# A change to a kernel

A Trainium2 kernel in raw Bass. Each change is traced through the code before it is run; then its result is given, and at the end why.

## The inputs

From the reference program:

~~~python
kernel_name = 'mk_hybrid_d1_jaxref_r8_1e54bb'
~~~

The reference program's inputs, by name, type and shape:

~~~text
L0_attn_a_x: float32 [4, 512, 128]
L0_attn_a_c_attn_w: float32 [384, 128]
L0_attn_a_c_attn_b: float32 [384]
L0_attn_a_q2l_w: float32 [32, 8]
L0_attn_a_q2l_b: float32 [32]
L0_attn_a_kv2l_w: float32 [32, 8]
L0_attn_a_kv2l_b: float32 [32]
L0_attn_a_l2o_w: float32 [8, 32]
L0_attn_a_l2o_b: float32 [8]
L0_attn_a_wqk_w: float32 [32, 32]
L0_attn_a_wqk_b: float32 [32]
L0_attn_a_cproj_w: float32 [128, 128]
L0_attn_a_cproj_b: float32 [128]
L0_attn_b_w_qkv: float32 [3, 16, 8, 128]
L0_attn_b_w_o: float32 [128, 128]
L0_ffn_Wq: float32 [128, 128]
L0_ffn_Wk: float32 [128, 128]
L0_ffn_Wv: float32 [128, 128]
L0_ffn_Wo: float32 [128, 128]
L0_ffn_bo: float32 [128]
L0_ffn_Wr: float32 [128, 8]
L0_ffn_We1: float32 [8, 128, 512]
L0_ffn_be1: float32 [8, 512]
L0_ffn_We2: float32 [8, 512, 128]
L0_ffn_be2: float32 [8, 128]
L0_ffn_ln1_g: float32 [128]
L0_ffn_ln1_b: float32 [128]
L0_ffn_ln2_g: float32 [128]
L0_ffn_ln2_b: float32 [128]
~~~

## The kernel

This version passes the check below. Parts that the changes do not touch are left out, as marked.

~~~python
from contextlib import ExitStack
import numpy as np
import concourse.bass as bass
from concourse import mybir
from concourse.alu_op_type import AluOpType as ALU
ACT = mybir.ActivationFunctionType
AX = mybir.AxisListType
F32 = mybir.dt.float32
F32R = mybir.dt.float32r
BF16 = mybir.dt.bfloat16
U32 = mybir.dt.uint32
P = 128
T = 512
QT = T // P
H = 16
HD = 8
LAT = 32
GH = 4
NG = H // GH
E = 8
FC = 4
NEG = -1e30
LAYERS = ("latent", "ffn", "causal", "ffn")
M_ROW = 24
LEAD, GRAIN, SWITCH = 10000, 1, 500
SOON = {}
M_ROW_LAT = 96
def constants():
    cols, at, n = [], {}, 0
    def put(name, a):
        nonlocal n
        full = np.zeros((P, a.shape[1]), np.float32)
        full[: a.shape[0]] = a
        cols.append(full)
        at[name] = (n, n + a.shape[1])
        n += a.shape[1]
    eye = np.eye(P, dtype=np.float32)
    i = np.arange(P)
    put("ident", eye)
    put("mask_qk", np.where(i[None, :] > i[:, None], np.float32(NEG), np.float32(0)))
    put("mask_kq", np.where(i[:, None] > i[None, :], np.float32(NEG), np.float32(0)))
    exponent = np.arange(0, LAT, 2, dtype=np.float32) / np.float32(LAT)
    inv = (np.float32(1.0) / np.power(np.float32(10000.0), exponent)).astype(np.float32)
    freqs = np.outer(np.arange(T, dtype=np.float32), inv).astype(np.float32)
    cos = np.repeat(np.cos(freqs), 2, axis=1).T.astype(np.float32)
    sin = np.repeat(np.sin(freqs), 2, axis=1).T.astype(np.float32)
    put("cos_sin", np.concatenate([cos, sin, cos, sin]))
    put("own_head", (i[:, None] // HD == np.arange(H)[None, :]).astype(np.float32))
    i32 = np.eye(LAT, dtype=np.float32)
    rot_t = np.zeros((LAT, LAT), np.float32)
    for k in range(0, LAT, 2):
        rot_t[k + 1, k] = -1.0
        rot_t[k, k + 1] = 1.0
    put("sum3", np.tile(np.concatenate([i32, i32, i32, np.zeros_like(i32)], 1), (4, 1)))
    s = i % 32
    put("q_low", ((s >= 8) & (s < 16)).astype(np.float32)[:, None])
    put("k_low", ((s >= 16) & (s < 24)).astype(np.float32)[:, None])
    put("k_one", ((s == M_ROW) | (s == M_ROW + 1)).astype(np.float32)[:, None])
    put("lq_low", ((i >= 32) & (i < 64)).astype(np.float32)[:, None])
    put("lk_low", ((i >= 64) & (i < 96)).astype(np.float32)[:, None])
    put("lk_one", np.stack([(i - M_ROW_LAT) // 2 == j for j in range(GH)], 1).astype(np.float32))
    put("zero", np.zeros((P, 1), np.float32))
    put("expert", np.tile(np.arange(E, dtype=np.float32)[None], (P, 1)))
    put("neg_half", np.full((P, QT), -0.5, np.float32))
    put("eye_rot", np.concatenate([i32, rot_t], 1))
    put("eye_rot2", np.concatenate([i32, rot_t, i32, rot_t], 1))
    put("eye4", np.tile(i32, (1, 4)))
    return np.concatenate(cols, 1), at
CONST, CONST_AT = constants()
PASS, TURN, ROWS = 216, 430, 880
LATENCY = {"pe": 200, "dve": 180, "act": 220, "pool": 160}
SPREAD = 4 * 480
TABLE = 1300
def sequence_tasks(s):
    t = {}
    def add(eng, name, ns, *before):
        t[eng, name] = (ns, [b for b in before if b is not None])
    for L, kind in enumerate(LAYERS):
        def span(n):
            return PASS * n // QT + (60 if kind != "ffn" else 0)
        here = (s, L)
        last = [("dve", ("end", s, L - 1))] if L else []
        add("dve", ("norm", *here), 1240, *last)
        add("pool", ("norm", *here), 1300, ("dve", ("norm", *here)))
        add("dve", ("apply", *here), 1030, ("pool", ("norm", *here)))
        add("pe", ("yT", *here), TURN, ("dve", ("apply", *here)))
        add("act", ("yT", *here), 480, ("pe", ("yT", *here)))
        add("pe", ("v", *here), ROWS, ("act", ("yT", *here)))
        add("act", ("v", *here), 480, ("pe", ("v", *here)))
        for g in range(NG):
# ... lines 91 to 131 left out
            for kt in reversed(range(QT)):
# ... lines 133 to 137 left out
                    order = ("pe", name)
                name = ("av", s, L, g, kt)
                prev = ("pe", ("av", s, L, g, kt + 1)) if kt < QT - 1 else \
                    ("act", ("av", s, L, g - 1, 0)) if g else None
                add("pe", name, 4 * PASS * w // QT + 60, ("act", ("v", *here)), ("act", ("st", s, L, g, kt, GH - 1)), prev)
            add("act", ("av", s, L, g, 0), 480, ("pe", ("av", s, L, g, 0)), ("pe", ("oT", s, L, g - 1)) if g else None)
            add("pe", ("oT", s, L, g), TURN, ("act", ("av", s, L, g, 0)))
# ... lines 145 to 151 left out
                add("pool", ("zero", *here), 3500, ("pe", ("cT", *here)))
            add("dve", ("end", *here), 0, ("dve", ("wo", *here)))
            continue
        add("dve", ("wo", *here), 2700, ("pe", ("wo", *here)))
        add("pool", ("wo", *here), 1300, ("dve", ("wo", *here)))
        add("dve", ("z", *here), 2500, ("pool", ("wo", *here)))
        add("pe", ("zT", *here), TURN, ("dve", ("z", *here)))
        add("act", ("zT", *here), 480, ("pe", ("zT", *here)))
# ... lines 160 to 167 left out
        add("pe", ("gT", *here), TURN, ("dve", ("gate", *here)))
        add("act", ("gT", *here), 480, ("pe", ("gT", *here)))
        add("pe", ("be2", *here), ROWS, ("act", ("gT", *here)))
        for e in range(E):
            for ch in range(FC):
                h = ("h", s, L, e, ch)
                k = FC * e + ch - 1
                add("pe", h, 3 * PASS, ("dve", ("split", *here)), ("pe", ("h", s, L, k // FC, k % FC)) if k >= 0 else None)
                add("act", h, 575, ("pe", h), ("act", ("h", s, L, k // FC, k % FC)) if k >= 0 else None)
            o = ("o", s, L, e)
            add("pe", o, 16 * PASS, ("act", h), ("pe", ("o", s, L, e - 1)) if e else None)
            add("dve", o, 1060 if e else 610, ("pe", o), ("dve", ("gate", *here)))
        add("dve", ("be2", *here), 2700, ("pe", ("be2", *here)), ("dve", o))
        add("pool", ("be2", *here), 1300, ("dve", ("be2", *here)))
        add("dve", ("end", *here), 3250, ("pool", ("be2", *here)))
    return t
class Plan:
    RINGS = {"misc": ("pq", "pk", "m1q", "m1k", "m2q", "m2k", "mT", "oT", "wo", "rt", "be2"),
             "scores": ("st", "h", "yT", "v", "cT", "zT", "gT"), "smax": ("max", "o")}
    COUNTED = {"values": ("pe", ("av",)), "copies": ("act", ("av",)), "parts": ("act", ("pq", "pk", "m2q", "m2k")),
               "stats": ("dve", ("norm", "wo", "be2")), "applied": ("dve", ("apply",)),
               "folds": ("dve", ("fold",)), "shifts": ("act", ("mT",)), "spreads": ("act", ("spread",)), "zs": ("dve", ("z",)), "z_highs": ("act", ("split",)), "z_lows": ("dve", ("split",)),
               "routes": ("dve", ("rt",)), "tops": ("dve", ("top",)), "gates": ("dve", ("gate",)),
               "exps": ("act", ("rt", "top"))}
    BANKS = 6
    SLOTS = 3
    def __init__(self, lead=LEAD, grain=GRAIN, switch=SWITCH, soon=SOON):
        tasks = {}
        for s in range(2):
            tasks.update(sequence_tasks(s))
        ns, before = tasks["dve", ("norm", 1, 0)]
        tasks["dve", ("norm", 1, 0)] = (ns, before + [("dve", ("oT", 0, 0, NG - 1))])
        ns, before = tasks["act", ("spread", 1, 1, 0)]
        tasks["act", ("spread", 1, 1, 0)] = (ns, before + [("pool", ("zero", 1, 0))])
        reader = {"misc": "dve", "scores": "act", "smax": "dve"}
        for (eng, name), (ns, before) in list(tasks.items()):
# ... lines 204 to 207 left out
        after = {k: [] for k in tasks}
        for k, (_, before) in tasks.items():
# ... lines 210 to 220 left out
        self.order = {"pe": [], "dve": [], "act": [], "pool": []}
        self.n = {r: {} for r in (*self.RINGS, *self.COUNTED)}
        self.n_read = {r: {} for r in self.RINGS}
        self.slot, self.before, self.bank, self.bank_before = {}, {}, {}, {}
        end, clock = {}, dict.fromkeys(self.order, 0)
        banks, filled = [(0, n) for n in range(self.BANKS)], {}
        table, last = "exp", None
# ... lines 228 to 230 left out
        while ready:
            best = None
            for k in ready:
                eng, name = k
                what = name[0]
                start = max([clock[eng]] + [end[x] + LATENCY[x[0]] for x in tasks[k][1]])
                ring = next((r for r, members in self.RINGS.items() if what in members), None)
                if ring and eng == "pe":
                    if not banks:
                        continue
                    start = max(start, min(banks)[0])
# ... lines 242 to 244 left out
                        if ("dve", before[0]) not in end:
                            continue
                        start = max(start, end["dve", before[0]] + LATENCY["dve"])
                done = sum(x[0] in ("norm", "wo", "be2") for x in self.order["pool"])
                if eng == "pool" and what in ("norm", "wo", "be2") and \
                        list(self.n["stats"])[done:done + 1] != [name]:
                    continue
                if eng == "pe" and what in ("st", "h") and name[-1] == 0:
# ... lines 253 to 258 left out
                if eng == "pe" and what in ("st", "h") and last not in (what, None):
                    wait += switch
                key = (wait // grain, -rank[k] - (lead if name[1] == 0 else 0) - soon.get(what, 0))
                if best is None or key < best[0]:
                    best = (key, k, start, ring)
            assert best, "the tasks wait for each other"
            _, k, start, ring = best
            eng, name = k
            what = name[0]
            ready.remove(k)
# ... lines 269 to 273 left out
                last = what
            if ring and eng == "pe":
                self.add(ring, name)
                banks.sort()
                self.bank[name] = banks.pop(0)[1]
                self.bank_before[name] = filled.get(self.bank[name])
                filled[self.bank[name]] = (ring, name)
            if ring and eng == reader[ring]:
                self.n_read[ring][name] = len(self.n_read[ring])
            if k == ("dve", name) and what == "split":
                banks.append((end[k] + LATENCY[eng], self.bank["zT", *name[1:]]))
            elif ring and eng == reader[ring] and what != "zT":
                banks.append((end[k] + LATENCY[eng], self.bank[name]))
# ... lines 287 to 306 left out
    def add(self, ring, name):
        self.n[ring][name] = len(self.n[ring])
    def count(self, ring, *name):
        return self.n[ring][name] + 1
    def read(self, ring, *name):
        return self.n_read[ring][name] + 1
PLAN = Plan()
def hybrid_kernel(nc, x, wa, ba, q2l, q2lb, kv2l, kv2lb, l2o, l2ob, wqk, wqkb, cproj, cprojb,
                  wqkv, wo_b, wq, wk, wv, wo, bo, wr, we1, be1, we2, be2, g1, b1, g2, b2, const, out):
    with ExitStack() as ctx:
        def sb(name, shape, dt=F32):
            return ctx.enter_context(nc.sbuf_tensor(name, shape, dt))
        def sem(name):
            return ctx.enter_context(nc.semaphore(name))
        ps = ctx.enter_context(nc.psum_tensor("ps", [P, 8, T], F32))
        O_BANK = (Plan.BANKS, Plan.BANKS + 1)
        cst = sb("cst", [P, CONST.shape[1]])
        ident_bf = sb("ident_bf", [P, P], BF16)
        mask_bf = sb("mask_bf", [P, 2, P], BF16)
# ... lines 326 to 343 left out
        ys = sb("ys", [P, 2, QT, P])
        turned = sb("turned", [P, 2, T])
        va = sb("va", [P, 2, QT, H, 2 * HD])
        os_ = sb("os_", [P, 2, T])
        ctxs = sb("ctxs", [P, 2, QT, P])
        gates = sb("gates", [P, 2, QT, E])
# ... lines 350 to 360 left out
        tmp, cprojT, bcast = ctxs[:, 0], ys[:, 0, 0, :], ys[:, 0, 1:3, :]
        rden = sb("rden", [P, QT, GH])
        st6 = sb("st6", [P, QT, 6])
        vare = sb("vare", [P, QT])
        mv = sb("mv", [P, 2, QT, 2])
        rstd = sb("rstd", [P, 2, QT])
        lg = sb("lg", [P, 2, 5, QT, E])
# ... lines 368 to 373 left out
        def c(name):
            a, b = CONST_AT[name]
            return cst[:, a:b]
        loaded = sem("loaded")
        loaded_small = sem("loaded_small")
# ... lines 379 to 382 left out
        prep_dve = sem("prep_dve")
        with nc.Block() as block:
            n_loads = {loaded: 0, loaded_small: 0, loaded_late: 0}
            def load(queue, dst, src, signal):
                n_loads[signal] += 16
                queue.dma_start(dst, src, allow_slow_non_contiguous=True).then_inc(signal, 16)
            @block.sync
            def _(sp):
                def every_partition(a, n, p=P):
                    return a.rearrange("(o n) -> o n", o=1).broadcast_to([p, n])
                load(sp, cst[:], const, loaded)
                load(sp, raw[:, 0:3, :], wa.rearrange("(s o) d -> o s d", s=3), loaded)
                load(sp, raw[:, 3, :], cproj, loaded)
                load(sp, raw[:, 4:7, :], wqkv.rearrange("s h k m -> (h k) s m"), loaded)
                load(sp, raw[:, 7, :], wo_b, loaded)
                load(sp, small[0:LAT, 4:12], q2l, loaded)
                load(sp, small[0:LAT, 12:20], kv2l, loaded)
                load(sp, small[0:LAT, 24:32], l2o.rearrange("o l -> l o"), loaded)
                load(sp, raw[:, 8, :], wq, loaded)
                load(sp, bcast[:, 0, :], wk, loaded)
                load(sp, small[0:LAT, 32:64], wqk.rearrange("o l -> l o"), loaded)
                load(sp, rows[:, 5, :], every_partition(cprojb, P), loaded)
                sp.dma_start(we1_raw, we1.rearrange("e d f -> d e f")).then_inc(we1_in, 16)
                load(sp, w_v[:, 1, :], wv, loaded_late)
                load(sp, w_o[:, 1, :], wo, loaded_late)
                for r, a in enumerate((bo, g1, b1, g2, b2)):
                    load(sp, rows[:, r, :], every_partition(a, P), loaded_late)
                load(sp, wr_sb[:], wr, loaded_late)
                load(sp, be1_sb[:], be1.rearrange("e (c p) -> p (e c)", p=P), loaded_late)
                load(sp, be2_sb[0:E, :], be2, loaded_late)
                load(sp, be2_sb[32:32 + E, :], be2, loaded_late)
                load(sp, we2_sb[:], we2.rearrange("e (c p) d -> p e c d", p=P), loaded_late)
                sp.wait_ge(loaded_late, n_loads[loaded_late])
            @block.gpsimd
            def _(pool):
                load(pool, small[:, 0:3], ba.rearrange("(s o) -> o s", s=3), loaded_small)
                load(pool, small[0:LAT, 20:21], q2lb.rearrange("(n o) -> n o", o=1), loaded_small)
                load(pool, small[0:LAT, 21:22], kv2lb.rearrange("(n o) -> n o", o=1), loaded_small)
                for r in range(3):
                    load(pool, small[r * LAT:(r + 1) * LAT, 64:65], wqkb.rearrange("(n o) -> n o", o=1), loaded_small)
                for h in range(H):
                    load(pool, small[h * HD:(h + 1) * HD, 65:66], l2ob.rearrange("(n o) -> n o", o=1), loaded_small)
            @block.scalar
            def _(act):
                act.wait_ge(we1_in, 16)
                act.copy(we1_parts[:, 0].rearrange("p e n -> p (e n)"), we1_raw).then_inc(we1_high, 1)
            @block.vector
            def _(dve):
                done = [0]
                def step(ins):
                    done[0] += 1
                    ins.then_inc(prep_dve, 1)
                    dve.wait_ge(prep_dve, done[0])
                step(dve.memset(va[:], 1.0))
                step(dve.memset(ps[:, O_BANK[0]:O_BANK[1] + 1, :], 0.0))
                step(dve.memset(w_m2q[:], 0.0))
                step(dve.memset(wrep[:], 0.0))
                step(dve.memset(bq_m2[:], 0.0))
# ... lines 441 to 495 left out
            @block.tensor
            def _(pe):
                ident = c("ident")
                pe.wait_ge(loaded, n_loads[loaded])
                pe.wait_ge(loaded_small, n_loads[loaded_small])
                pe.transpose(ps[:, 0, 0:P], raw[:, 2, :], ident)
                pe.transpose(ps[:, 0, P:2 * P], raw[:, 3, :], ident)
                pe.transpose(ps[:, 0, 2 * P:3 * P], raw[:, 4, :], ident)
                pe.transpose(ps[:, 0, 3 * P:4 * P], raw[:, 5, :], ident)
                pe.transpose(ps[:, 1, 0:P], raw[:, 6, :], ident)
                pe.transpose(ps[:, 1, P:2 * P], raw[:, 7, :], ident).then_inc(prep_pe, 1)
                pe.wait_ge(prep_dve, PREP_REP)
                pe.matmul(ps[:, 2, 0:64], tmp[0:LAT, 0, :], c("eye_rot")[0:LAT], start=True, stop=True,
                          skip_group_check=True)
                pe.matmul(ps[:, 2, 64:128], tmp[0:LAT, 1, :], c("eye_rot")[0:LAT], start=True, stop=True,
                          skip_group_check=True)
                pe.matmul(ps[:, 2, 128:160], c("eye4")[0:LAT], small[0:LAT, 32:64], start=True, stop=True,
                          skip_group_check=True)
                pe.matmul(ps[:, 2, 160:168], tmp[0:LAT, 2, :], small[0:LAT, 12:20], start=True, stop=True,
                          skip_group_check=True)
                pe.matmul(ps[:, 2, 168:169], tmp[0:LAT, 2, :], small[0:LAT, 21:22], start=True, stop=True,
                          skip_group_check=True).then_inc(prep_pe, 1)
                for m in range(2):
                    pe.wait_ge(prep_dve, PREP_BLOCKD + 3 * m)
                    bd = blockd.rearrange("p h l -> p (h l)")
                    for half in range(2):
                        pe.matmul(ps[:, 3 + half, :], raw[:, m, :], bd[:, half * T:(half + 1) * T],
                                  start=True, stop=True)
                    for pair in range(H // 2):
                        pe.matmul(ps[:, 5, pair:pair + 1], bd[:, pair * P:(pair + 1) * P], small[:, m:m + 1],
                                  start=True, stop=False, skip_group_check=True)
                        ins = pe.matmul(ps[:, 5, pair:pair + 1], c("eye_rot2")[0:LAT],
                                        small[0:LAT, 20 + m:21 + m], start=False, stop=True,
                                        skip_group_check=True)
                    ins.then_inc(prep_pe, 1)
                    if m == 0:
                        pe.matmul(ps[:, 2, 192:256], tmp[0:LAT, 1, :], c("eye_rot")[0:LAT], start=True,
                                  stop=True).then_inc(prep_pe, 1)
                pe.wait_ge(prep_dve, PREP_OUT)
                pe.matmul(ps[:, 0, 0:P], bcast[:, 0, :], cprojT[:], start=True, stop=True).then_inc(prep_pe, 1)
                pe.wait_ge(prep_dve, PREP_OUT + 2)
                pe.matmul(ps[:, 1, 0:P], bcast[:, 1, :], cprojT[:], start=True, stop=False)
                pe.matmul(ps[:, 1, 0:P], tmp[:, 3, :], w_o[:, 0, :], start=False, stop=True).then_inc(prep_pe, 1)
        x_in = sem("x_in")
        misc_full = sem("misc_full")
        misc_done = sem("misc_done")
# ... lines 542 to 546 left out
        o_copied = sem("o_copied")
# ... lines 548 to 559 left out
        var_ready = sem("var_ready")
        rstd_ready = sem("rstd_ready")
        dve_step = sem("dve_step")
        pool_step = sem("pool_step")
        zeroed = sem("zeroed")
        seq_done = sem("seq_done")
        stored = sem("stored")
        turn_sems = [x_in, misc_full, misc_done, st_full, st_done, sm_full, sm_done, av_done, o_copied,
                     parts, spread, normed, folded, shifted, z_ready, z_high, z_low, logits, exped, gdiff, gated, var_ready,
                     rstd_ready, dve_step, pool_step, zeroed, seq_done, stored]
        xv = x.rearrange("(n s) (t p) d -> n s p t d", p=P, s=2)
        ov = out.rearrange("(n s) (t p) d -> n s p t d", p=P, s=2)
        LAST = len(LAYERS) - 1
        count, read = PLAN.count, PLAN.read
        def bank_of(*name):
            return ps[:, PLAN.bank[name], :]
        def queries(s, L, g, j):
            if LAYERS[L] == "latent":
                return q_lat[:, g % 2, j, :]
            return q_x[:, g % 2, :] if s == 0 else q_lat[:, g % 2, 0, :]
        def z_part(s, L, n):
            return queries(s, L, 0, 0) if n else k_all[:, s]
        def keys(s, L, g, j):
            return k_ops[:, 1 if LAYERS[L] == "latent" else s, g % 2, j, :]
        with nc.Fori(0, x.shape[0] // 2) as b:
            with nc.Block() as block:
                @block.sync
                def _(sp):
                    for s in range(2):
                        sp.dma_start(xs[:, s], xv[b, s]).then_inc(x_in, 16)
                    ends = [n for n in PLAN.order["dve"] if n[0] == "end" and n[2] == LAST]
                    for k, name in enumerate(ends):
                        sp.wait_ge(seq_done, k + 1)
                        sp.dma_start(ov[b, name[1]], xs[:, name[1]]).then_inc(stored, 16)
                    sp.wait_ge(stored, 32)
                @block.gpsimd
                def _(pool):
                    for name in PLAN.order["pool"]:
                        what, s, L = name[:3]
                        if name in PLAN.n["stats"]:
                            n = count("stats", *name)
                            eps = 1e-5 if what == "norm" else 1e-6
                            pool.wait_ge(var_ready, n)
                            pool.tensor_scalar(vare[:], mv[:, s, :, 1], eps, None, ALU.add).then_inc(pool_step, 1)
                            pool.wait_ge(pool_step, n)
                            pool.tensor_tensor(rstd[:, s], vare[:], c("neg_half"), ALU.pow).then_inc(rstd_ready, 1)
                        if what == "zero":
                            pool.wait_ge(st_full, count("scores", "cT", s, L))
                            pool.memset(k_ops[:, 1].bitcast(F32), 0.0).then_inc(zeroed, 1)
                @block.tensor
                def _(pe):
                    ident = c("ident")
                    def open_bank(*name):
                        before = PLAN.bank_before[name]
                        if before and before[1][0] == "zT":
                            pe.wait_ge(z_low, count("z_lows", "split", *before[1][1:]))
                            return bank_of(*name)
                        if before and before[0] == "misc":
                            pe.wait_ge(misc_done, PLAN.read(*before[:1], *before[1]))
                        elif before and before[0] == "scores":
                            pe.wait_ge(st_done, PLAN.read(*before[:1], *before[1]))
                        elif before:
                            pe.wait_ge(sm_done, PLAN.read(*before[:1], *before[1]))
                        return bank_of(*name)
                    def turn(src, name):
                        bank = open_bank(*name)
                        for t in range(QT):
                            ins = pe.transpose(bank[:, t * P:(t + 1) * P], src[:, t, :], ident)
                        ins.then_inc(st_full if name in PLAN.n["scores"] else misc_full, 1)
                    def rows_out(lhs, w, name):
                        bank = open_bank(*name)
                        n = w.shape[1]
                        for t in range(QT):
                            ins = pe.matmul(bank[:, t * n:(t + 1) * n], lhs[:, t * P:(t + 1) * P], w,
                                            start=True, stop=True, skip_group_check=True)
                        ins.then_inc(st_full if name in PLAN.n["scores"] else misc_full, 1)
                    def columns_out(w, src, name):
                        bank = open_bank(*name)
                        pe.matmul(bank, w, src, start=True, stop=True).then_inc(misc_full, 1)
                    for name in PLAN.order["pe"]:
# ... lines 640 to 700 left out
                        elif what == "av":
                            g, kt = name[3:]
                            pe.wait_ge(st_done, read("scores", "v", s, L))
                            pe.wait_ge(st_done, read("scores", "st", s, L, g, kt, GH - 1))
                            if kt == QT - 1 and NG * L + g > 0:
                                pl, pg = divmod(NG * L + g - 1, NG)
                                pe.wait_ge(o_copied, count("copies", "av", s, pl, pg, 0))
                            lo = 0 if kind == "ffn" else kt * P
                            slot = PLAN.slot[name]
                            for j in range(GH):
                                ins = pe.matmul(ps[32 * j:32 * j + 2 * HD, O_BANK[s], lo:T],
                                                va[:, s, kt, GH * g + j, :], wide[:, slot, j, lo:T],
                                                start=(kt == QT - 1), stop=(kt == 0), skip_group_check=True)
                            ins.then_inc(av_done, 1)
                        elif what == "oT":
                            pe.wait_ge(o_copied, count("copies", "av", s, L, name[3], 0))
                            turn(os_[:, s].rearrange("p (t n) -> p t n", t=QT), name)
                        elif what == "cT":
# ... lines 719 to 765 left out
                def _(act):
                    def slot_free(*unit):
                        before = PLAN.before[unit]
                        if before and before[0] == "av":
                            act.wait_ge(av_done, count("values", *before))
                        elif before:
                            act.wait_ge(sm_full, count("smax", *before))
                    for name in PLAN.order["act"]:
# ... lines 774 to 826 left out
                        elif what == "av" and name[4] == 0:
                            g = name[3]
                            act.wait_ge(av_done, count("values", *name))
                            if NG * L + g > 0:
                                pl, pg = divmod(NG * L + g - 1, NG)
                                act.wait_ge(misc_full, count("misc", "oT", s, pl, pg))
                            act.copy(os_[:, s], ps[:, O_BANK[s], :]).then_inc(o_copied, 1)
                        elif what == "rt":
                            act.wait_ge(logits, count("routes", *name))
                            act.activation(lg[:, s, 1], lg[:, s, 0], ACT.Exp).then_inc(exped, 1)
# ... lines 837 to 848 left out
                def _(dve):
                    n_step = 0
                    def step(ins):
                        nonlocal n_step
                        n_step += 1
                        ins.then_inc(dve_step, 1)
                        dve.wait_ge(dve_step, n_step)
                    def every_tile(row):
                        return row.unsqueeze(1).broadcast_to([P, QT, P])
                    def stats(s, src):
                        for t in range(QT):
                            ins = dve.bn_stats(st6[:, t, :], src[:, t, :])
                        step(ins)
                        for t in range(QT):
                            ins = dve.bn_aggr(mv[:, s, t, :], st6[:, t, :])
                        ins.then_inc(var_ready, 1)
                    def apply(s, dst, src, name):
                        dve.wait_ge(rstd_ready, count("stats", *name))
                        for t in range(QT):
                            ins = dve.tensor_scalar(dst[:, t, :], src[:, t, :], mv[:, s, t, 0:1],
                                                    rstd[:, s, t:t + 1], ALU.subtract, ALU.mult)
                        return ins
                    def filled(name):
                        dve.wait_ge(misc_full, count("misc", *name))
                        return bank_of(*name)
                    def gained(dst, gain, bias):
                        step(dve.tensor_tensor(dst, dst, every_tile(gain), ALU.mult))
                        return dve.tensor_tensor(dst, dst, every_tile(bias), ALU.add)
                    over = [P, QT, E]
                    dve.wait_ge(x_in, 32)
                    for name in PLAN.order["dve"]:
                        what, s, L = name[:3]
                        kind = LAYERS[L]
                        x_s = xs[:, s]
                        if what == "norm":
                            stats(s, x_s)
                        elif what == "apply":
                            apply(s, ys[:, s], x_s, ("norm", s, L)).then_inc(normed, 1)
                        elif what in ("m1q", "m1k"):
                            m, pair = int(what == "m1k"), 2 * name[3] + name[4]
# ... lines 889 to 958 left out
                        elif what == "wo":
                            bank = filled(name).rearrange("p (t d) -> p t d", t=QT)
                            old, dst = (ys[:, s], ctxs[:, s]) if kind == "ffn" else (x_s, x_s)
                            dve.tensor_tensor(dst, bank, old, ALU.add).then_inc(misc_done, 1)
                            dve.wait_ge(misc_done, read("misc", *name))
                            if kind == "latent":
                                step(dve.tensor_tensor(x_s, x_s, every_tile(bias_lat[:]), ALU.add))
                            if kind == "ffn":
                                step(dve.tensor_tensor(dst, dst, every_tile(rows[:, 0, :]), ALU.add))
                                stats(s, dst)
                        elif what == "z":
                            step(apply(s, ys[:, s], ctxs[:, s], ("wo", s, L)))
                            gained(ys[:, s], rows[:, 1, :], rows[:, 2, :]).then_inc(z_ready, 1)
                        elif what == "split":
                            dve.wait_ge(z_high, count("z_highs", "split", s, L))
                            high = z_part(s, L, 0).bitcast(F32)
                            dve.tensor_tensor(z_part(s, L, 1), bank_of("zT", s, L), high, ALU.subtract)\
# ... lines 976 to 1015 left out
                        elif what == "o":
                            e = name[3]
                            if e == 0:
                                dve.wait_ge(gated, count("gates", "gate", s, L))
                            dve.wait_ge(sm_full, count("smax", *name))
                            bank = bank_of(*name).rearrange("p (t d) -> p t d", t=QT)
                            total = ctxs[:, s]
                            if e == 0:
                                ins = dve.tensor_tensor(total, bank, gates[:, s, :, 0:1].broadcast_to([P, QT, P]),
                                                        ALU.mult)
                            else:
                                for t in range(QT):
                                    ins = dve.scalar_tensor_tensor(
                                        out=total[:, t, :], in0=bank[:, t, :], scalar=gates[:, s, t, e:e + 1],
                                        in1=total[:, t, :], op0=ALU.mult, op1=ALU.add)
                            ins.then_inc(sm_done, 1)
                            dve.wait_ge(sm_done, read("smax", *name))
                        elif what == "be2":
                            bank = filled(name).rearrange("p (t d) -> p t d", t=QT)
                            total = ctxs[:, s]
                            dve.tensor_tensor(total, bank, total, ALU.add).then_inc(misc_done, 1)
                            dve.wait_ge(misc_done, read("misc", *name))
                            step(dve.tensor_tensor(total, total, ys[:, s], ALU.add))
                            stats(s, total)
                        elif what == "end" and kind == "ffn":
                            total = ctxs[:, s]
                            step(apply(s, total, total, ("be2", s, L)))
                            step(gained(total, rows[:, 3, :], rows[:, 4, :]))
                            ins = dve.tensor_tensor(x_s, x_s, total, ALU.add)
                            if L == LAST:
                                ins.then_inc(seq_done, 1)
                            else:
                                step(ins)
# ... lines 1049 to 1052 left out
PREP_REP = 8 + 5 + 3 + 6
PREP_BLOCKD = PREP_REP + 2 + 6 + 2 + 1
PREP_OUT = PREP_BLOCKD - 1 + 6 + 3 + 3
_INS = ["L0_attn_a_x", "L0_attn_a_c_attn_w", "L0_attn_a_c_attn_b", "L0_attn_a_q2l_w", "L0_attn_a_q2l_b",
# ... lines 1057 to 1061 left out
def kernel(**inputs):
# ... lines 1063 to 1066 left out
    for name in _INS:
        a = np.ascontiguousarray(inputs[name])
        arrays[name + "_dram"] = a
        args.append(nc.dram_tensor(name + "_dram", a.shape, mybir.dt.from_np(a.dtype), kind="ExternalInput").ap())
    arrays["const_dram"] = CONST
    args.append(nc.dram_tensor("const_dram", CONST.shape, F32, kind="ExternalInput").ap())
    args.append(nc.dram_tensor("out_dram", (4, T, P), F32, kind="ExternalOutput").ap())
# ... lines 1074 to 1077 left out
~~~

## The check

Each version is built for the chip and then run in the instruction-level simulator with its race detector on. The run must end, and the outputs must be finite and agree with the reference within bounds. A version can fail by a data race, a semaphore race, a deadlock, NaN or inf, wrong values, a read of memory that it has not written, or a refusal by the build. The simulator fills memory that was never written with NaN and refuses most reads of bytes that still belong to an earlier tile.

## Change 1, to the kernel above

~~~diff
--- before.py
+++ after.py
@@ -22,7 +22,7 @@
 NEG = -1e30
 LAYERS = ("latent", "ffn", "causal", "ffn")
 M_ROW = 24
-LEAD, GRAIN, SWITCH = 10000, 1, 500
+LEAD, GRAIN, SWITCH = 50000, 1, 500
 SOON = {}
 M_ROW_LAT = 96
 def constants():
@@ -80,8 +80,8 @@
             return PASS * n // QT + (60 if kind != "ffn" else 0)
         here = (s, L)
         last = [("dve", ("end", s, L - 1))] if L else []
-        add("dve", ("norm", *here), 1240, *last)
-        add("pool", ("norm", *here), 1300, ("dve", ("norm", *here)))
+        add("dve", ("norm", *here), 1450, *last)
+        add("pool", ("norm", *here), 1150, ("dve", ("norm", *here)))
         add("dve", ("apply", *here), 1030, ("pool", ("norm", *here)))
         add("pe", ("yT", *here), TURN, ("dve", ("apply", *here)))
         add("act", ("yT", *here), 480, ("pe", ("yT", *here)))
@@ -138,7 +138,7 @@
                     order = ("pe", name)
                 name = ("av", s, L, g, kt)
                 prev = ("pe", ("av", s, L, g, kt + 1)) if kt < QT - 1 else \
-                    ("act", ("av", s, L, g - 1, 0)) if g else None
+                    ("pe", ("av", s, L, g - 1, 0)) if g else None
                 add("pe", name, 4 * PASS * w // QT + 60, ("act", ("v", *here)), ("act", ("st", s, L, g, kt, GH - 1)), prev)
             add("act", ("av", s, L, g, 0), 480, ("pe", ("av", s, L, g, 0)), ("pe", ("oT", s, L, g - 1)) if g else None)
             add("pe", ("oT", s, L, g), TURN, ("act", ("av", s, L, g, 0)))
@@ -152,8 +152,8 @@
                 add("pool", ("zero", *here), 3500, ("pe", ("cT", *here)))
             add("dve", ("end", *here), 0, ("dve", ("wo", *here)))
             continue
-        add("dve", ("wo", *here), 2700, ("pe", ("wo", *here)))
-        add("pool", ("wo", *here), 1300, ("dve", ("wo", *here)))
+        add("dve", ("wo", *here), 2900, ("pe", ("wo", *here)))
+        add("pool", ("wo", *here), 1150, ("dve", ("wo", *here)))
         add("dve", ("z", *here), 2500, ("pool", ("wo", *here)))
         add("pe", ("zT", *here), TURN, ("dve", ("z", *here)))
         add("act", ("zT", *here), 480, ("pe", ("zT", *here)))
@@ -168,6 +168,7 @@
         add("pe", ("gT", *here), TURN, ("dve", ("gate", *here)))
         add("act", ("gT", *here), 480, ("pe", ("gT", *here)))
         add("pe", ("be2", *here), ROWS, ("act", ("gT", *here)))
+        add("dve", ("be2", *here), 610, ("pe", ("be2", *here)))
         for e in range(E):
             for ch in range(FC):
                 h = ("h", s, L, e, ch)
@@ -176,20 +177,20 @@
                 add("act", h, 575, ("pe", h), ("act", ("h", s, L, k // FC, k % FC)) if k >= 0 else None)
             o = ("o", s, L, e)
             add("pe", o, 16 * PASS, ("act", h), ("pe", ("o", s, L, e - 1)) if e else None)
-            add("dve", o, 1060 if e else 610, ("pe", o), ("dve", ("gate", *here)))
-        add("dve", ("be2", *here), 2700, ("pe", ("be2", *here)), ("dve", o))
-        add("pool", ("be2", *here), 1300, ("dve", ("be2", *here)))
-        add("dve", ("end", *here), 3250, ("pool", ("be2", *here)))
+            add("dve", o, 1060, ("pe", o), ("dve", ("o", s, L, e - 1) if e else ("be2", *here)))
+        add("dve", ("sum", *here), 1450, ("dve", o))
+        add("pool", ("sum", *here), 1150, ("dve", ("sum", *here)))
+        add("dve", ("end", *here), 3250, ("pool", ("sum", *here)))
     return t
 class Plan:
     RINGS = {"misc": ("pq", "pk", "m1q", "m1k", "m2q", "m2k", "mT", "oT", "wo", "rt", "be2"),
              "scores": ("st", "h", "yT", "v", "cT", "zT", "gT"), "smax": ("max", "o")}
     COUNTED = {"values": ("pe", ("av",)), "copies": ("act", ("av",)), "parts": ("act", ("pq", "pk", "m2q", "m2k")),
-               "stats": ("dve", ("norm", "wo", "be2")), "applied": ("dve", ("apply",)),
+               "stats": ("dve", ("norm", "wo", "sum")), "applied": ("dve", ("apply",)),
                "folds": ("dve", ("fold",)), "shifts": ("act", ("mT",)), "spreads": ("act", ("spread",)), "zs": ("dve", ("z",)), "z_highs": ("act", ("split",)), "z_lows": ("dve", ("split",)),
                "routes": ("dve", ("rt",)), "tops": ("dve", ("top",)), "gates": ("dve", ("gate",)),
                "exps": ("act", ("rt", "top"))}
-    BANKS = 6
+    BANKS = 8
     SLOTS = 3
     def __init__(self, lead=LEAD, grain=GRAIN, switch=SWITCH, soon=SOON):
         tasks = {}
@@ -235,7 +236,8 @@
                 what = name[0]
                 start = max([clock[eng]] + [end[x] + LATENCY[x[0]] for x in tasks[k][1]])
                 ring = next((r for r, members in self.RINGS.items() if what in members), None)
-                if ring and eng == "pe":
+                opens = eng == "pe" and (ring or what == "av" and name[4] == QT - 1)
+                if opens:
                     if not banks:
                         continue
                     start = max(start, min(banks)[0])
@@ -245,8 +247,8 @@
                         if ("dve", before[0]) not in end:
                             continue
                         start = max(start, end["dve", before[0]] + LATENCY["dve"])
-                done = sum(x[0] in ("norm", "wo", "be2") for x in self.order["pool"])
-                if eng == "pool" and what in ("norm", "wo", "be2") and \
+                done = sum(x[0] in ("norm", "wo", "sum") for x in self.order["pool"])
+                if eng == "pool" and what in ("norm", "wo", "sum") and \
                         list(self.n["stats"])[done:done + 1] != [name]:
                     continue
                 if eng == "pe" and what in ("st", "h") and name[-1] == 0:
@@ -260,9 +262,9 @@
                     wait += switch
                 key = (wait // grain, -rank[k] - (lead if name[1] == 0 else 0) - soon.get(what, 0))
                 if best is None or key < best[0]:
-                    best = (key, k, start, ring)
+                    best = (key, k, start, ring, opens)
             assert best, "the tasks wait for each other"
-            _, k, start, ring = best
+            _, k, start, ring, opens = best
             eng, name = k
             what = name[0]
             ready.remove(k)
@@ -274,13 +276,16 @@
                 last = what
             if ring and eng == "pe":
                 self.add(ring, name)
+            if opens:
                 banks.sort()
                 self.bank[name] = banks.pop(0)[1]
                 self.bank_before[name] = filled.get(self.bank[name])
-                filled[self.bank[name]] = (ring, name)
+                filled[self.bank[name]] = (ring, name) if ring else ("copies", (*name[:4], 0))
             if ring and eng == reader[ring]:
                 self.n_read[ring][name] = len(self.n_read[ring])
-            if k == ("dve", name) and what == "split":
+            if eng == "act" and what == "av":
+                banks.append((end[k] + LATENCY[eng], self.bank[(*name[:4], QT - 1)]))
+            elif k == ("dve", name) and what == "split":
                 banks.append((end[k] + LATENCY[eng], self.bank["zT", *name[1:]]))
             elif ring and eng == reader[ring] and what != "zT":
                 banks.append((end[k] + LATENCY[eng], self.bank[name]))
@@ -319,7 +324,6 @@
         def sem(name):
             return ctx.enter_context(nc.semaphore(name))
         ps = ctx.enter_context(nc.psum_tensor("ps", [P, 8, T], F32))
-        O_BANK = (Plan.BANKS, Plan.BANKS + 1)
         cst = sb("cst", [P, CONST.shape[1]])
         ident_bf = sb("ident_bf", [P, P], BF16)
         mask_bf = sb("mask_bf", [P, 2, P], BF16)
@@ -361,7 +365,7 @@
         tmp, cprojT, bcast = ctxs[:, 0], ys[:, 0, 0, :], ys[:, 0, 1:3, :]
         rden = sb("rden", [P, QT, GH])
         st6 = sb("st6", [P, QT, 6])
-        vare = sb("vare", [P, QT])
+        vare = sb("vare", [P, 2, QT])
         mv = sb("mv", [P, 2, QT, 2])
         rstd = sb("rstd", [P, 2, QT])
         lg = sb("lg", [P, 2, 5, QT, E])
@@ -434,7 +438,7 @@
                     ins.then_inc(prep_dve, 1)
                     dve.wait_ge(prep_dve, done[0])
                 step(dve.memset(va[:], 1.0))
-                step(dve.memset(ps[:, O_BANK[0]:O_BANK[1] + 1, :], 0.0))
+                step(dve.memset(ps[:], 0.0))
                 step(dve.memset(w_m2q[:], 0.0))
                 step(dve.memset(wrep[:], 0.0))
                 step(dve.memset(bq_m2[:], 0.0))
@@ -496,6 +500,7 @@
             @block.tensor
             def _(pe):
                 ident = c("ident")
+                pe.wait_ge(prep_dve, 2)
                 pe.wait_ge(loaded, n_loads[loaded])
                 pe.wait_ge(loaded_small, n_loads[loaded_small])
                 pe.transpose(ps[:, 0, 0:P], raw[:, 2, :], ident)
@@ -560,13 +565,12 @@
         var_ready = sem("var_ready")
         rstd_ready = sem("rstd_ready")
         dve_step = sem("dve_step")
-        pool_step = sem("pool_step")
         zeroed = sem("zeroed")
         seq_done = sem("seq_done")
         stored = sem("stored")
         turn_sems = [x_in, misc_full, misc_done, st_full, st_done, sm_full, sm_done, av_done, o_copied,
                      parts, spread, normed, folded, shifted, z_ready, z_high, z_low, logits, exped, gdiff, gated, var_ready,
-                     rstd_ready, dve_step, pool_step, zeroed, seq_done, stored]
+                     rstd_ready, dve_step, zeroed, seq_done, stored]
         xv = x.rearrange("(n s) (t p) d -> n s p t d", p=P, s=2)
         ov = out.rearrange("(n s) (t p) d -> n s p t d", p=P, s=2)
         LAST = len(LAYERS) - 1
@@ -577,6 +581,8 @@
             if LAYERS[L] == "latent":
                 return q_lat[:, g % 2, j, :]
             return q_x[:, g % 2, :] if s == 0 else q_lat[:, g % 2, 0, :]
+        def sums_bank(s, L, g):
+            return bank_of("av", s, L, g, QT - 1)
         def z_part(s, L, n):
             return queries(s, L, 0, 0) if n else k_all[:, s]
         def keys(s, L, g, j):
@@ -598,11 +604,8 @@
                         what, s, L = name[:3]
                         if name in PLAN.n["stats"]:
                             n = count("stats", *name)
-                            eps = 1e-5 if what == "norm" else 1e-6
                             pool.wait_ge(var_ready, n)
-                            pool.tensor_scalar(vare[:], mv[:, s, :, 1], eps, None, ALU.add).then_inc(pool_step, 1)
-                            pool.wait_ge(pool_step, n)
-                            pool.tensor_tensor(rstd[:, s], vare[:], c("neg_half"), ALU.pow).then_inc(rstd_ready, 1)
+                            pool.tensor_tensor(rstd[:, s], vare[:, s], c("neg_half"), ALU.pow).then_inc(rstd_ready, 1)
                         if what == "zero":
                             pool.wait_ge(st_full, count("scores", "cT", s, L))
                             pool.memset(k_ops[:, 1].bitcast(F32), 0.0).then_inc(zeroed, 1)
@@ -614,7 +617,9 @@
                         if before and before[1][0] == "zT":
                             pe.wait_ge(z_low, count("z_lows", "split", *before[1][1:]))
                             return bank_of(*name)
-                        if before and before[0] == "misc":
+                        if before and before[0] == "copies":
+                            pe.wait_ge(o_copied, count("copies", *before[1]))
+                        elif before and before[0] == "misc":
                             pe.wait_ge(misc_done, PLAN.read(*before[:1], *before[1]))
                         elif before and before[0] == "scores":
                             pe.wait_ge(st_done, PLAN.read(*before[:1], *before[1]))
@@ -702,13 +707,11 @@
                             g, kt = name[3:]
                             pe.wait_ge(st_done, read("scores", "v", s, L))
                             pe.wait_ge(st_done, read("scores", "st", s, L, g, kt, GH - 1))
-                            if kt == QT - 1 and NG * L + g > 0:
-                                pl, pg = divmod(NG * L + g - 1, NG)
-                                pe.wait_ge(o_copied, count("copies", "av", s, pl, pg, 0))
+                            bank = open_bank(*name) if kt == QT - 1 else sums_bank(s, L, g)
                             lo = 0 if kind == "ffn" else kt * P
                             slot = PLAN.slot[name]
                             for j in range(GH):
-                                ins = pe.matmul(ps[32 * j:32 * j + 2 * HD, O_BANK[s], lo:T],
+                                ins = pe.matmul(bank[32 * j:32 * j + 2 * HD, lo:T],
                                                 va[:, s, kt, GH * g + j, :], wide[:, slot, j, lo:T],
                                                 start=(kt == QT - 1), stop=(kt == 0), skip_group_check=True)
                             ins.then_inc(av_done, 1)
@@ -830,7 +833,7 @@
                             if NG * L + g > 0:
                                 pl, pg = divmod(NG * L + g - 1, NG)
                                 act.wait_ge(misc_full, count("misc", "oT", s, pl, pg))
-                            act.copy(os_[:, s], ps[:, O_BANK[s], :]).then_inc(o_copied, 1)
+                            act.copy(os_[:, s], sums_bank(s, L, g)).then_inc(o_copied, 1)
                         elif what == "rt":
                             act.wait_ge(logits, count("routes", *name))
                             act.activation(lg[:, s, 1], lg[:, s, 0], ACT.Exp).then_inc(exped, 1)
@@ -855,13 +858,14 @@
                         dve.wait_ge(dve_step, n_step)
                     def every_tile(row):
                         return row.unsqueeze(1).broadcast_to([P, QT, P])
-                    def stats(s, src):
+                    def stats(s, src, eps):
                         for t in range(QT):
                             ins = dve.bn_stats(st6[:, t, :], src[:, t, :])
                         step(ins)
                         for t in range(QT):
                             ins = dve.bn_aggr(mv[:, s, t, :], st6[:, t, :])
-                        ins.then_inc(var_ready, 1)
+                        step(ins)
+                        dve.tensor_scalar(vare[:, s], mv[:, s, :, 1], eps, None, ALU.add).then_inc(var_ready, 1)
                     def apply(s, dst, src, name):
                         dve.wait_ge(rstd_ready, count("stats", *name))
                         for t in range(QT):
@@ -881,7 +885,7 @@
                         kind = LAYERS[L]
                         x_s = xs[:, s]
                         if what == "norm":
-                            stats(s, x_s)
+                            stats(s, x_s, 1e-5)
                         elif what == "apply":
                             apply(s, ys[:, s], x_s, ("norm", s, L)).then_inc(normed, 1)
                         elif what in ("m1q", "m1k"):
@@ -965,7 +969,7 @@
                                 step(dve.tensor_tensor(x_s, x_s, every_tile(bias_lat[:]), ALU.add))
                             if kind == "ffn":
                                 step(dve.tensor_tensor(dst, dst, every_tile(rows[:, 0, :]), ALU.add))
-                                stats(s, dst)
+                                stats(s, dst, 1e-6)
                         elif what == "z":
                             step(apply(s, ys[:, s], ctxs[:, s], ("wo", s, L)))
                             gained(ys[:, s], rows[:, 1, :], rows[:, 2, :]).then_inc(z_ready, 1)
@@ -1020,26 +1024,21 @@
                             dve.wait_ge(sm_full, count("smax", *name))
                             bank = bank_of(*name).rearrange("p (t d) -> p t d", t=QT)
                             total = ctxs[:, s]
-                            if e == 0:
-                                ins = dve.tensor_tensor(total, bank, gates[:, s, :, 0:1].broadcast_to([P, QT, P]),
-                                                        ALU.mult)
-                            else:
-                                for t in range(QT):
-                                    ins = dve.scalar_tensor_tensor(
-                                        out=total[:, t, :], in0=bank[:, t, :], scalar=gates[:, s, t, e:e + 1],
-                                        in1=total[:, t, :], op0=ALU.mult, op1=ALU.add)
+                            for t in range(QT):
+                                ins = dve.scalar_tensor_tensor(
+                                    out=total[:, t, :], in0=bank[:, t, :], scalar=gates[:, s, t, e:e + 1],
+                                    in1=total[:, t, :], op0=ALU.mult, op1=ALU.add)
                             ins.then_inc(sm_done, 1)
                             dve.wait_ge(sm_done, read("smax", *name))
                         elif what == "be2":
                             bank = filled(name).rearrange("p (t d) -> p t d", t=QT)
-                            total = ctxs[:, s]
-                            dve.tensor_tensor(total, bank, total, ALU.add).then_inc(misc_done, 1)
+                            dve.tensor_tensor(ctxs[:, s], bank, ys[:, s], ALU.add).then_inc(misc_done, 1)
                             dve.wait_ge(misc_done, read("misc", *name))
-                            step(dve.tensor_tensor(total, total, ys[:, s], ALU.add))
-                            stats(s, total)
+                        elif what == "sum":
+                            stats(s, ctxs[:, s], 1e-6)
                         elif what == "end" and kind == "ffn":
                             total = ctxs[:, s]
-                            step(apply(s, total, total, ("be2", s, L)))
+                            step(apply(s, total, total, ("sum", s, L)))
                             step(gained(total, rows[:, 3, :], rows[:, 4, :]))
                             ins = dve.tensor_tensor(x_s, x_s, total, ALU.add)
                             if L == LAST:
~~~

### Trace

1. Hunks in order.
- `LEAD` 50000: engine orders only.
- `norm`, `wo` durations: orders only.
- `av` predecessor becomes PE `av` of group g-1 instead of its ACT copy.
- DVE `be2` moves before the `o` tasks; new task `sum` on DVE and Pool; `end` follows `sum`.
- `COUNTED["stats"]` takes `sum` for `be2`; `BANKS` 6 to 8.
- `opens`, `bank`, `bank_before`, `filled`, `banks.append`: `av` groups join the bank pool.
- `O_BANK` removed; `vare` becomes [P,2,QT]; `ps` memset covers 8 banks; prep PE gains `wait_ge(prep_dve, 2)`.
- `pool_step` removed; eps addition moves to DVE `stats`.
- `open_bank` gains a `copies` branch; `av` matmul and ACT copy use `sums_bank`.
- DVE `o`, `be2`, `sum`, `end` rewritten around `ctxs[:, s]`.
Parts of `__init__`, `kernel` and `sequence_tasks` are left out; they are not guessed at.

2. Prep. Could the larger memset hit PE prep writes in banks 0 to 5? DVE steps are `va` (count 1) and `ps` (count 2), and each `step` increments on completion. PE now starts with `pe.wait_ge(prep_dve, 2)` before its first transpose into `ps[:, 0, 0:P]`. The number of DVE steps is unchanged, so `PREP_REP` and later constants hold. The printed prep ACT work touches only `we1_raw` and `we1_parts`. The memset is fp32 on VectorE, a dtype it may write to PSUM.

3. Plan bookkeeping for one group, s=0, L=0, g=0. PE task `("av",0,0,0,3)` has ring None and `name[4] == QT - 1`, so it opens: bank popped, `bank_before` set, `filled[bank] = ("copies", ("av",0,0,0,0))`. Tasks kt=2,1,0 do not open. ACT `("av",0,0,0,0)` appends `self.bank[("av",0,0,0,3)]`, the same key. `sums_bank` reads `bank_of("av", s, L, g, 3)`, again that key. The last group, s=1, L=2, g=3, has the same key shapes.

4. Can the next user of a sum bank write while ACT still copies? Its `before[0]` is `"copies"`, and `pe.wait_ge(o_copied, count("copies", *before[1]))` looks up the tuple ending in 0, which is the ACT name counted in `copies`. The copy itself carries `.then_inc(o_copied, 1)`, and ScalarE is strict FIFO, so count n means copy n. In the other direction, `av` on a bank left by a `misc`, `scores` or `smax` user goes through `open_bank` and waits for that reader; a `zT` bank waits for `z_low`. Both sides are ordered.

5. The removed PE wait on the previous copy: what else did it order? `os_[:, s]` is overwritten by ACT only after `act.wait_ge(misc_full, count("misc", "oT", s, pl, pg))`, and `oT` waits its own `o_copied`. `wide` slots are released by `av_done`, incremented by every kt. Group g+1 writes its own bank while group g is unread, because a bank returns to `banks` only when the ACT copy is scheduled. No printed access loses its order.

6. Accumulation in a rotated bank. For causal or latent, kt=3 writes columns 384:512 with `start=True`; kt=2 writes 256:512 with `start=False`; kt=0 writes 0:512. By the Trainium skill's PSUM page the start clears written-bits over the whole bank for each quadrant touched, so columns 256:384 are overwritten at kt=2 and 384:512 accumulate. The four j outputs begin at partitions 0, 32, 64, 96, one quadrant each, so no j clears another's bits. No other task can take the bank between kt=3 and the copy.

7. Rows 32j+16 to 32j+31 are not written by `av` yet are copied into `os_`. Formerly they stayed zero. Are they ever unwritten or unordered now? `step(dve.memset(ps[:], 0.0))` fills every bank, and later contents come from PE tasks earlier in the queue; `av_done` follows them since matmuls complete in order. They can hold leftovers such as masked scores near -1e30, which are finite. The transpose turns those rows into columns 32j+16 and up, separate from the 16 useful ones. A zero in those columns could not have been used as a denominator before. The DVE `oT` body is left out; the printed lines show no route from these columns to the output.

8. Can the pool of 8 lock? A bank is popped only if a reader was already scheduled to free it, and every runtime wait in `open_bank` names that reader. ACT `av` depends on the earlier PE `oT`, and that edge is in the tasks. Running all eight banks into held sums would need about four unread groups per sequence, while each `st` also needs banks and `oT` has its own rank. `BANKS` rises by 2 as two fixed banks vanish. For `o`, DVE now needs `be2`, whose PE work follows `gT`; before, it needed `gate`. Each expert costs PE 4*3*216 + 16*216 = 6048, so eight outputs filling the pool ahead of the short gate path looks remote. It stays a small residual risk as the greedy order cannot be fully replayed.

9. Statistics. DVE: `bn_stats` four times, `step`, `bn_aggr` four times, `step`, then `tensor_scalar` from `mv[:, s, :, 1]` ([P,4], stride 2) into `vare[:, s]` ([P,4]) with `.then_inc(var_ready, 1)`. The new step covers the read of `mv`. Pool waits `var_ready >= n` and reads `vare[:, s]` against `neg_half` [P,4], all SBUF. Could the next `stats` for the same s overwrite `vare[:, s]` under Pool? Between them DVE runs `apply`, `z` or `end`, each of which waits `rstd_ready` for that statistic. For the other s the slice differs, which is what the added dimension gives. The former Pool read-after-write vanishes with `pool_step`; no printed use of that name remains.

10. Names of statistics. Per ffn layer they are norm, wo, sum. Pool's test `name in PLAN.n["stats"]` accepts `("sum", s, L)`; the ordering guard lists `sum`; `end` waits `count("stats", "sum", s, L)`. Eps is 1e-5 for norm and 1e-6 for wo and sum, as before.

11. Values in ffn. `be2` writes ctxs = bank + ys with ys the normalised z; `z` has read old ctxs earlier on DVE, and PE `be2` depends on `gT`, hence on `gate`. The wait on `misc_done` makes ctxs visible. Then e=0..7 add gate times bank, each followed by a `sm_done` wait; `gated` is still awaited at e=0. `sum` follows `o` 7. The total is the same sum in another order. `scalar_tensor_tensor` has one PSUM input, which VectorE allows.

12. Loop turn. Semaphores are listed in `turn_sems` without `pool_step`; a bank with no `bank_before` relies on the block boundary as other banks did. SBUF growth is 16 bytes per partition.

13. Weighing: no certain fault was met. The riskiest new access is the ACT copy from a rotating bank, closed by the `copies` branch of `open_bank` and, for leftover rows, by the full `ps` memset. Residual risk lies in the replanned order over left-out lines. The forecast is a pass.

Verdict before the run: it passes the check (chance of passing: 86 in 100).

### Result

The version passed the check.

## Why change 1 passed

A near version failed with a data race:

~~~text
PsumBankConflict: PSUM bank conflict (core 0): PE WRITE(ps) and the earlier DVE WRITE(ps) both use PSUM bank 0, partitions 0-31, and nothing orders them: the earlier instruction is DVE instruction #2 and engine PE is only synchronized with DVE instructions through #0.
Prior Instruction I-110 : DVE Memset wait:S[prep_dve]>=1 out=[dt.float32@ps_set:[[4096, 128], [1, 4096]]] mode=Const constant=0  update:S[prep_dve]++1
[cut]
~~~

From that version to this one:

~~~diff
--- before.py
+++ after.py
@@ -501,4 +501,5 @@
             def _(pe):
                 ident = c("ident")
+                pe.wait_ge(prep_dve, 2)
                 pe.wait_ge(loaded, n_loads[loaded])
                 pe.wait_ge(loaded_small, n_loads[loaded_small])
~~~

The easiest place to break was the start of prep. `step(dve.memset(ps[:], 0.0))` now zeroes all 8 banks; the old memset covered only banks 6 and 7. PE prep opens with `pe.transpose(ps[:, 0, 0:P], raw[:, 2, :], ident)`, which writes bank 0. Before the change the two were disjoint, so PE needed no wait on DVE there.

The line that keeps it right is `pe.wait_ge(prep_dve, 2)`. `step` adds one on each completion: `va` gives 1, `ps` gives 2.

The near version differs only by lacking that line. Its message names a PE write and a DVE Memset on bank 0, partitions 0-31. The Memset carries `wait:S[prep_dve]>=1` and is DVE instruction #2, with PE synchronized only through #0. The part shown does not print the PE instruction; it is likely that first transpose. The load waits order PE against DMAs only, and `pe.wait_ge(prep_dve, PREP_REP)`, value 22, comes after the six transposes.

The deciding rule, that two engines' accesses to one bank and quadrant must be ordered, comes from the message and the Trainium skill's PSUM page, which says the chip raises `PSUM_COLLISION`. Not run on a chip.

In the main loop, rotated sum banks are guarded by `pe.wait_ge(o_copied, count("copies", *before[1]))`.

The trace in hindsight. Step 2 decided it, with the correct count of 2; step 13 ranks the rotating bank as riskiest instead, though the near run failed at the memset.
Step 3 names the wrong last group: `ffn` layers run `av` too (`lo = 0 if kind == "ffn"`, and the `divmod` over `NG * L + g` runs through every layer), so the last is s=1, L=3, g=3; its key has the same shape.
Step 8: "A bank is popped only if a reader was already scheduled to free it" fails for the first eight pops, since `banks` starts with 8 free entries whose `bank_before` is None; step 12 notes such banks.
Step 7's claim about unused columns rests on the left-out `oT` body, and step 8's "looks remote" is an estimate. The pass shows that this plan builds without meeting `assert best`, and that leftover rows did no harm under the simulator.

To carry over. When a PSUM memset is widened to banks that another engine writes in the same block, check that engine's first write for a wait on the memset's own completion count. Waits on loads whose issuing engine has not itself waited for the memset, or a later wait on the same semaphore, do not order it.
